# A change to a kernel

A Trainium2 kernel in raw Bass. Each change is traced through the code before it is run; then its result is given, and at the end why.

## The inputs

The reference program's inputs, by name, type and shape:

~~~text
x: float32 [32, 256, 256]
cond_1024: float32 [32, 256]
ctx_1024: float32 [32, 256, 256]
L0_xcond_W_mod: float32 [256, 1536]
L0_xcond_b_mod: float32 [1536]
L0_xcond_W_qkv: float32 [256, 768]
L0_xcond_b_qkv: float32 [768]
L0_xcond_W_proj: float32 [256, 256]
L0_xcond_b_proj: float32 [256]
L0_xcond_W_qc: float32 [256, 256]
L0_xcond_b_qc: float32 [256]
L0_xcond_W_kvc: float32 [256, 512]
L0_xcond_b_kvc: float32 [512]
L0_xcond_W_cproj: float32 [256, 256]
L0_xcond_b_cproj: float32 [256]
L0_xcond_W_mlp1: float32 [256, 1024]
L0_xcond_b_mlp1: float32 [1024]
L0_xcond_W_mlp2: float32 [1024, 256]
L0_xcond_b_mlp2: float32 [256]
~~~

## The kernel

This version passes the check below. Parts that the changes do not touch are left out, as marked.

~~~python
from contextlib import ExitStack
import concourse.bass as bass
from concourse import mybir
F32 = mybir.dt.float32
F16 = mybir.dt.float16
ALU = mybir.AluOpType
ACT = mybir.ActivationFunctionType
AX_X = mybir.AxisListType.X
P = 128
LN_EPS = 1e-6
TILES = 16
SHIFT_UNIT = 64.0
# ... lines 13 to 35 left out
BANK = {
# ... lines 37 to 39 left out
AHEAD = {
# ... lines 41 to 54 left out
    31: {"max_cross": 2, "exp_cross": 8, "k": -1, "k_hi": -1, "r_back_self": 1, "qc_lo": 1, "normc": 4,
        "split_cross": 2, "m_cross": 3, "m_copy_cross": 4, "o_gather_cross": 7, "o_recip_cross": 8,
        "o_norm_cross": 2, "o_hi_cross": 2, "cproj": -4, "x3": -10, "ln3": -9, "norm3": -8, "t3": -8, "t3_hi": -8,
        "t3_lo": -8, "xm": -8, "mlp1_0": -8, "mlp1_1": -8, "mlp1_2": -8, "mlp1_3": -8, "gelu": -8, "g_hi_0": -4,
        "g_hi_1": -4, "g_hi_2": -2, "g_hi_3": -2, "g_lo_0": 2, "g_lo_1": 2, "g_lo_2": 2, "g_lo_3": 1, "mlp2_1": 1,
        "mlp2_2": 3, "mlp2_3": -4, "y": -2, "y_add": -2, "store": -1},
}
# ... lines 62 to 70 stand in the diff
    def __init__(self, n):
        self.n, self.pair, self.u = n, n // 2, n % 2
def moment(step, n):
    lag, half, slot = PLAN[step]
    return ((n + lag) * 2 + half) * TILES + slot - AHEAD.get(n, {}).get(step, 0)
# ... lines 76 to 100 left out
        for bank in set(BANK.values()):
# ... lines 102 to 105 left out
        self.last = max(max(at for _, at in self.steps), max(self.av))
def block_kernel(nc, x, cond, ctx_in, W_mod, b_mod, W_qkv, b_qkv, W_proj, b_proj, W_qc, b_qc, W_kvc, b_kvc,
                 W_cproj, b_cproj, W_mlp1, b_mlp1, W_mlp2, b_mlp2, out):
    NB, T, D = x.shape
    F = W_mlp1.shape[1]
    C, FC = D // P, F // P
    NH = 16
    HD = D // NH
    assert (NB, T, D, HD, C, FC) == (32, 256, 256, 16, 2, 8)
    PAIRS = NH // 2
    KINDS = ("self", "cross")
# ... lines 117 to 120 left out
    with ExitStack() as stack:
# ... lines 122 to 125 left out
        def sem(name):
            return stack.enter_context(nc.semaphore(name))
        def sems(name):
            return [sem(f"{name}_{u}") for u in range(2)]
        max_ps, exp_ps, o_ps, dense_ps = psum("max_ps", 2), psum("exp_ps", 2), psum("o_ps", 1), psum("dense_ps", 3)
# ... lines 131 to 134 left out
        w_hi = {n: sb(f"{n}_hi", [P, *s], F16) for n, s in w_shapes.items()}
        w_lo = {n: sb(f"{n}_lo", [P, *s], F16) for n, s in w_shapes.items()}
        ident = sb("ident", [P, P])
        ident16 = sb("ident16", [P, P], F16)
# ... lines 139 to 141 left out
        cols_a_all = sb("cols_a_all", [P, NB, 6])
# ... lines 143 to 149 left out
        X3 = sb("X3", [P, 2, D])
        Y = sb("Y", [P, 2, D])
# ... lines 152 to 160 left out
        rows_b = sb("rows_b", [P, 2, 2, D])
# ... lines 162 to 164 left out
        V = {k: sb(f"V_{k}", [P, 2, 2, NH, 2 * HD]) for k in KINDS}
# ... lines 166 to 170 left out
        o_sb = {k: sb(f"o_sb_{k}", [P, 2, C * T]) for k in KINDS}
        o_n = {k: sb(f"o_n_{k}", [P, C, T]) for k in KINDS}
        o_d = {k: sb(f"o_d_{k}", [P, 32]) for k in KINDS}
        o_r = {k: sb(f"o_r_{k}", [P, 32]) for k in KINDS}
        o_rb = {k: sb(f"o_rb_{k}", [P, C, T]) for k in KINDS}
        ot = {k: sb(f"ot_{k}", [P, 2, C, T], F16) for k in KINDS}
        G = sb("G", [P, FC, T])
        g_split = sb("g_split", [P, 2, FC, T], F16)
# ... lines 179 to 183 left out
        ready = {n: sem(f"ready_{n}") for n in BANK}
        taken = {n: sem(f"taken_{n}") for n in BANK}
        max_ready = {k: sem(f"max_ready_{k}") for k in KINDS}
        max_taken = {k: sem(f"max_taken_{k}") for k in KINDS}
        exp_ready = {k: sem(f"exp_ready_{k}") for k in KINDS}
        exp_taken = {k: sem(f"exp_taken_{k}") for k in KINDS}
        av_done = {k: sem(f"av_done_{k}") for k in KINDS}
        mh_step = {k: sem(f"mh_step_{k}") for k in KINDS}
        o_copied = {k: sem(f"o_copied_{k}") for k in KINDS}
        o_recip = {k: sem(f"o_recip_{k}") for k in KINDS}
        o_mult = {k: sem(f"o_mult_{k}") for k in KINDS}
        ot_hi, ot_lo = ({k: sem(f"{n}_{k}") for k in KINDS} for n in ("ot_hi", "ot_lo"))
        stats_done, mv_done = ({k: sem(f"{n}_{k}") for k in LN} for n in ("stats", "mv"))
        norm_step = {k: sem(f"norm_step_{k}") for k in LN}
# ... lines 198 to 204 stand in the diff
        mrow_in = {k: sems(f"mrow_{k}") for k in KINDS}
        o_n_in, o_d_in, r_out, o_rb_in = (
            {k: sems(f"{n}_{k}") for k in KINDS} for n in ("o_n_in", "o_d_in", "r_out", "o_rb_in"))
        bias_in, cond_in, late_in = sem("bias_in"), sem("cond_in"), sem("late_in")
        mod_in, mod_rest_in, b_mod_in = sem("mod_in"), sem("mod_rest_in"), sem("b_mod_in")
        w_in = [sem(f"w_in_{i}") for i in range(4)]
        w_hi_done, w_lo_done, mlp2_lo_done = sem("w_hi_done"), sem("w_lo_done"), sem("mlp2_lo_done")
# ... lines 212 to 223 stand in the diff
        def dmas(b, n):
            return (b.pair + 1) * (16 * n)
        def wait_dmas_before(eng, pair_of_sems, b, n):
            if b.n == 0:
                return
            eng.wait_ge(pair_of_sems[1 - b.u], dmas(Batch(b.n - 1), n))
# ... lines 230 to 234 left out
        stage = {"qkv": flat(probs)[:, 0:C * 3 * D], "proj": flat(probs)[:, C * 3 * D:C * 4 * D], "mlp1": flat(G),
                 "kvc": flat(o_sb["self"]), "qc": flat(o_n["self"]), "cproj": flat(o_n["cross"]),
                 "mlp2": g_split[:].rearrange("p s f t -> p (s f t)").bitcast(F32)}
        staged = {n: t.rearrange("p (k n) -> p k n", k=w_shapes[n][0]) for n, t in stage.items()}
        W_ORDER = ("qkv", "mlp1", "kvc", "proj", "qc", "cproj", "mlp2")
        w_wait = {"qkv": (0, 16), "mlp1": (1, 16), "kvc": (2, 64), "proj": (2, 64), "qc": (2, 64), "cproj": (2, 64),
                  "mlp2": (3, 16)}
# ... lines 242 to 248 stand in the diff
        PLAIN_COLS = {"qkv": slice(2 * D, 3 * D), "qc": None, "kvc": slice(D, 2 * D)}
        def w_parts(name, w):
            parts = []
# ... lines 252 to 262 left out
        MOD = room[0:NB, 0:6 * D]
        b_mod_rows = flat(probs)[0:NB, C * 4 * D:C * 4 * D + 6 * D]
        room2 = k_stack["cross"][:].rearrange("p u a b -> p (u a b)").bitcast(F32)
        cnd, cexp, cden, crec = (room2[0:NB, i * D:(i + 1) * D] for i in range(4))
        csil, v_bias = room2[0:NB, 4 * D:5 * D], room2[0:NB, 5 * D:6 * D]
        wm = V["self"][:].rearrange("p u t h d -> p (u t h d)")
        wm2 = V["cross"][:].rearrange("p u t h d -> p (u t h d)")
# ... lines 270 to 272 left out
        cT = sb("cT", [P, C, NB])
        shT = sb("shT", [P, 2, 4, NB], F16)
# ... lines 275 to 277 left out
        b_qk_col = sb("b_qk_col", [P, 2 * C])
        b_m1_col = sb("b_m1_col", [P, FC])
        b_kvc_col = sb("b_kvc_col", [P, 2 * C])
        def three(eng, dst, a_hi, a_lo, b_hi, b_lo, first=True, last=True):
            eng.matmul(dst, a_hi, b_hi, start=first, stop=False)
            eng.matmul(dst, a_hi, b_lo, start=False, stop=False)
            return eng.matmul(dst, a_lo, b_hi, start=False, stop=last)
# ... lines 285 to 287 left out
        def _(sp):
# ... lines 289 to 322 left out
            def sp_wait(s, value):
                if value > 0:
                    sp.wait_ge(s, value)
# ... lines 326 to 339 left out
            def do_stack(b, n):
# ... lines 341 to 346 left out
                for sign, parts in ((1, (1, 2) if n[0] == "q" else (0, 1)), (0, (0,) if n[0] == "q" else (2,))):
                    sp_wait(hi_done[n] if sign else taken[n], b.n + 1)
                    stack_of = (q_stack if n[0] == "q" else k_stack)[kind]
                    for part in parts:
                        for ab in range(2):
                            at = 64 * ab + HD * part
                            nc.sync.dma_start(stack_of[at:at + HD, b.u], split[n][64 * ab:64 * ab + 64, sign]
                                              ).then_inc(stacked[n][b.u], 16)
            def mrow(b, kind):
                sp_wait(taken[f"m_{kind}"], b.n + 1)
# ... lines 357 to 362 stand in the diff
                    sp.wait_ge(w_lo_done, w_turn("qc" if kind == "self" else "cproj"))
                sp_wait(o_copied[kind], b.n * 4 + 4)
                nc.sync.dma_start(o_d[kind][:], o_sb[kind][1:P:32].rearrange("p g (a e) -> p (g a) e", e=32)
                                  ).then_inc(o_d_in[kind][b.u], 16)
                sp_wait(ot_lo[kind], b.n)
                for g in range(2):
                    nc.sync.dma_start(o_n[kind][64 * g:64 * g + 64], o_sb[kind][0:P:2, g]
                                      ).then_inc(o_n_in[kind][b.u], 16)
# ... lines 371 to 374 left out
            def r_fetch(b, kind):
                sp_wait(r_out[kind][b.u], dmas(b, 1))
                sp_wait(o_mult[kind], b.n)
                for g in range(2):
                    rows = r_dram[kind][b.u, :, g]
                    (j_step, j_n), (e_step, e_n) = [tuple(v) for v in rows.ap]
                    nc.sync.dma_start(o_rb[kind][64 * g:64 * g + 64],
# ... lines 382 to 387 stand in the diff
            def at(slot, due):
                if due("rows_out"):
                    rows_out()
# ... lines 391 to 405 left out
                for n in split:
                    if (b := due(f"stack_{n}")):
# ... lines 408 to 448 stand in the diff
                    for c in range(C):
                        mm = pe.matmul(exp_ps[0:NB, i], cT[:, c], (wm, wm2)[c][:, (i + 1) * 2 * D:(i + 2) * 2 * D],
                                       start=c == 0, stop=c == C - 1)
                mm.then_inc(pe_set, 1)
            def mod_turn():
                pe.wait_ge(dve_set, dve_value["mod_add"])
                for i in range(2 * C):
                    mm = pe.transpose(o_ps[:, 0, i * NB:(i + 1) * NB], MOD[:, 3 * D + i * P:3 * D + (i + 1) * P],
                                      ident[0:NB, 0:NB])
                mm.then_inc(pe_set, 1)
            def shift():
# ... lines 460 to 476 left out
            def row_c():
# ... lines 478 to 480 left out
                for c in range(C):
                    mm = three(pe, exp_ps[0:NB, 1, 0:D], vcT[:, 0, c], vcT[:, 1, c], w_hi["cproj"][:, c],
                               w_lo["cproj"][:, c], c == 0, c == C - 1)
                mm.then_inc(pe_set, 1)
            def gate():
                pe.wait_ge(dve_set, dve_value["row_v_out"])
                pe.wait_ge(w_lo_done, w_turn("proj"))
                for c in range(C):
                    mm = three(pe, o_ps[0:NB, 0, D:2 * D], vbT[:, 0, c], vbT[:, 1, c], w_hi["proj"][:, c],
                               w_lo["proj"][:, c], c == 0, c == C - 1)
                mm.then_inc(pe_set, 1)
            def tenant(b, unit):
                if (prev := line.tenant_before.get((unit, b.n))):
                    pe.wait_ge(taken[prev[0]], prev[1] + 1)
                return dense_ps[:, BANK[unit]]
            def turn(b, unit, k):
# ... lines 497 to 503 stand in the diff
                mm.then_inc(ready[unit], 1)
            def features_out(b, unit, src, name, col):
                if b.n == 0:
                    pe.wait_ge(w_lo_done, w_turn(name))
                ps = tenant(b, unit)
                for m in range(2):
                    for c in range(C):
                        w = slice(col + m * P, col + (m + 1) * P)
                        mm = three(pe, ps[:, m * T:(m + 1) * T], w_hi[name][:, c, w], w_lo[name][:, c, w],
                                   src[:, 0, c], src[:, 1, c], c == 0, c == C - 1)
                mm.then_inc(ready[unit], 1)
            def tokens_out(b, unit, src, name, col):
                if b.n == 0:
                    pe.wait_ge(w_lo_done, w_turn(name))
                ps = tenant(b, unit)
                for t in range(2):
                    tok = slice(t * P, (t + 1) * P)
                    for c in range(C):
                        mm = three(pe, ps[:, t * D:(t + 1) * D], src[:, 0, c, tok], src[:, 1, c, tok],
                                   w_hi[name][:, c, col:col + D], w_lo[name][:, c, col:col + D], c == 0, c == C - 1)
                mm.then_inc(ready[unit], 1)
            def turn_maxima(b, kind):
                pe.wait_ge(mh_step[kind], b.n * 2 + 2)
                ps = tenant(b, f"m_{kind}")
                for qt in range(2):
                    mm = pe.transpose(ps[:, 0:P].bitcast(F16)[:, qt * P:(qt + 1) * P],
                                      mh_wide[kind][:, 32 * qt:32 * qt + P], ident16[:])
                mm.then_inc(ready[f"m_{kind}"], 1)
            def mlp2_part(b, part):
                t, half = part // 2, part % 2
# ... lines 534 to 546 stand in the diff
                p = t // 2
                if t == 0:
                    for n in (("q", "k") if kind == "self" else ("qc", "kc")):
                        pe.wait_ge(stacked[n][b.u], dmas(b, STACK_DMAS[n]))
                    if kind == "self" and b.n == 0:
                        pe.wait_ge(dve_set, 3)
# ... lines 553 to 556 left out
                for qt in range(2):
                    for ab in range(2):
                        rows = slice(64 * ab, 64 * ab + PART)
                        mm = pe.matmul(max_ps[:, ab, qt * T:(qt + 1) * T], q_stack[kind][rows, b.u, p, qt * P:(qt + 1) * P],
# ... lines 561 to 580 left out
            def values(kind, b, g):
# ... lines 582 to 588 left out
                elif (prev := line.exp_before.get((kind, b.n))):
                    pe.wait_ge(o_copied[prev[0]], prev[1] * 4 + 4)
                for kt in range(2):
                    for j in range(4):
                        tile = 4 * g + j
                        mm = pe.matmul(o_ps[32 * j:32 * j + 32, 0, (g % 2) * T:(g % 2 + 1) * T],
                                       V[kind][:, b.u, kt, 4 * g + j], probs[:, tile % 8, kt * T:(kt + 1) * T],
                                       start=kt == 0, stop=kt == 1, tile_position=(0, 32 * j),
# ... lines 597 to 602 stand in the diff
                    mod_turn()
                if due("shift"):
                    shift()
                if due("row_v"):
                    row_v()
                if due("row_c"):
                    row_c()
# ... lines 610 to 658 left out
        def _(act):
            def split_weight(name):
                s, value = w_wait[name]
                act.wait_ge(w_in[s], value)
                for src, dst, scale in w_parts(name, w_hi[name]):
                    last = nc.scalar.activation(dst, src, ACT.Copy, scale=scale)
                last.then_inc(w_hi_done, 1)
            act.wait_ge(cond_in, 16)
            nc.scalar.activation(cexp, cnd, ACT.Exp, scale=-1.0).then_inc(act_set, 1)
            for n in range(2):
                for a in range(2):
# ... lines 670 to 676 stand in the diff
                wait_count(act, ready[reader], b.n)
                if scales is None:
                    last = nc.scalar.activation(xt[k][:, 0].rearrange("p c t -> p (c t)"), bank(unit), ACT.Copy)
                else:
                    for c in range(C):
                        last = nc.scalar.activation(xt[k][:, 0, c], bank(unit)[:, c * T:(c + 1) * T], ACT.Copy,
                                                    scale=scales[c])
                last.then_inc(hi_done[unit], 1)
            def bank(unit):
                return dense_ps[:, BANK[unit]]
# ... lines 687 to 693 left out
            def keep_values(b, unit, kind):
# ... lines 695 to 698 left out
                nc.scalar.activation(V[kind][:, b.u].rearrange("p t h (e n) -> p (t h) e n", n=2)[:, :, :, 0],
                                     bank(unit).rearrange("p (h e) -> p h e", e=HD), ACT.Copy).then_inc(taken[unit], 1)
            def gelu_hi(b, i):
                act.wait_ge(taken[f"mlp1_{i}"], b.n + 1)
                if i == 0:
                    if b.n == 0:
                        act.wait_ge(mlp2_lo_done, 1)
# ... lines 706 to 712 stand in the diff
                    kind, b, t = e
                    if t % 4 == 0:
                        if t >= 8:
                            act.wait_ge(av_done[kind], b.n * 4 + t // 4 - 1)
                        elif (prev := line.exp_before.get((kind, b.n))):
# ... lines 718 to 722 left out
                if (v := line.av.get(slot)):
                    kind, b, g = v
                    act.wait_ge(av_done[kind], b.n * 4 + g + 1)
                    if g == 0:
                        if kind == "self" and b.n == 0:
                            act.wait_ge(w_lo_done, w_turn("kvc"))
                        wait_dmas_before(act, o_d_in[kind], b, 1)
                        wait_dmas_before(act, o_n_in[kind], b, 2)
# ... lines 731 to 737 stand in the diff
                if (b := due("tc_hi")):
                    turn_hi(b, "tc", "c", None)
                if (b := due("kc_hi")):
                    if b.n == 0:
                        act.wait_ge(dve_set, dve_value["columns"])
# ... lines 743 to 749 left out
                if (b := due("gelu")):
                    nc.scalar.activation(gelu_primer[:], neg_half[:, 0:1], ACT.Gelu_apprx_tanh)
                    wait_count(act, g_lo, b.n * 4)
                    for i in range(4):
                        act.wait_ge(ready[f"mlp1_{i}"], b.n + 1)
                        for m in range(2):
                            f = 2 * i + m
                            last = nc.scalar.activation(G[:, f], bank(f"mlp1_{i}")[:, m * T:(m + 1) * T],
# ... lines 758 to 770 stand in the diff
                if (b := due("v_hi")):
                    keep_values(b, "v", "self")
                if (b := due("t2_hi")):
# ... lines 774 to 778 left out
        def _(dve):
# ... lines 780 to 784 left out
            def then(ins):
                links[0] += 1
                ins.then_inc(chain, 1)
                dve.wait_ge(chain, links[0])
            then(nc.vector.tensor_scalar_add(cden, cexp, 1.0))
            then(nc.vector.reciprocal(crec, cden))
            nc.vector.tensor_tensor(csil, cnd, crec, ALU.mult).then_inc(dve_set, 1)
            dve.wait_ge(pe_set, 1)
            nc.vector.tensor_copy(cT[:].rearrange("p c b -> p (c b)"), dense_ps[:, 0, 0:C * NB]).then_inc(dve_set, 1)
            def split_weight(name):
                dve.wait_ge(w_hi_done, w_turn(name))
                for (src, dst, scale), (_, hi, _) in zip(w_parts(name, w_lo[name]), w_parts(name, w_hi[name])):
# ... lines 797 to 818 stand in the diff
                    part = slice((i + 1) * 2 * D, (i + 2) * 2 * D)
                    last = nc.vector.tensor_tensor(MOD[:, part], exp_ps[0:NB, i], b_mod_rows[:, part], ALU.add)
                last.then_inc(dve_set, 1)
            def shift_split():
                dve.wait_ge(pe_set, pe_value["mod_turn"])
                turned = o_ps[:, 0, 0:4 * NB].rearrange("p (i c b) -> p i c b", i=2, c=C)
                nc.vector.tensor_copy(shT[:, 0, 2:4], turned[:, 0]).then_inc(dve_set, 1)
# ... lines 826 to 829 left out
            def columns():
# ... lines 831 to 855 left out
                nc.vector.tensor_tensor(bc_row, exp_ps[0:NB, 1, 0:D], b_rows["cproj"], ALU.add)
                nc.vector.tensor_tensor(gb_m, MOD[:, 5 * D:6 * D], b_rows["mlp2"], ALU.mult).then_inc(dve_set, 1)
# ... lines 858 to 861 left out
            def bank(unit):
                return dense_ps[:, BANK[unit]]
# ... lines 864 to 883 left out
            def project_lo(b, n, biases):
                dve.wait_ge(hi_done[n], b.n + 1)
                for c in range(C):
                    last = nc.vector.scalar_tensor_tensor(out=split[n][:, 0, c], in0=bank(n)[:, c * T:(c + 1) * T],
# ... lines 888 to 890 left out
            def split_maxima(b, kind):
                wait_count(dve, ready[f"m_{kind}"], b.n)
                dve.wait_ge(max_taken[kind], (b.n + 1) * TILES)
                view = mh[kind].rearrange("p q a s r -> p (q a) s r")
                top = mx[kind][:].rearrange("p q a r -> p (q a) r")
                nc.vector.tensor_scalar_mul(view[:, :, 0], top, -1.0 / SHIFT_UNIT).then_inc(mh_step[kind], 1)
                dve.wait_ge(mh_step[kind], b.n * 2 + 1)
# ... lines 898 to 906 stand in the diff
                    shift_split()
                if due("columns"):
                    columns()
                if due("shift_out"):
                    shift_out()
                if due("row_v_out"):
                    row_v_out()
# ... lines 914 to 925 left out
                if (m := line.max.get(slot)):
                    kind, b, t = m
                    dve.wait_ge(max_ready[kind], b.n * TILES + t + 2)
                    nc.vector.tensor_reduce(mx[kind][:, :, :, t // 2].rearrange("p q a -> p a q"),
                                            max_ps[:].rearrange("p a (q k) -> p a q k", q=2), AX_X, ALU.max
                                            ).then_inc(max_taken[kind], 2)
                if (b := due("ln1")):
# ... lines 933 to 943 stand in the diff
                if (b := due("x3")):
                    dve.wait_ge(ready["cproj"], b.n + 1)
                    dve.wait_ge(xc_done, b.n + 1)
                    wait_count(dve, y_done, b.n)
                    nc.vector.tensor_tensor(X3[:].rearrange("p t d -> p (t d)"), bank("cproj"),
                                            XC[:, b.u].rearrange("p t d -> p (t d)"), ALU.add).then_inc(taken["cproj"], 1)
# ... lines 950 to 958 left out
                if (b := due("x2")):
# ... lines 960 to 962 left out
                    nc.vector.tensor_tensor(X2[:, b.u], bank("proj").rearrange("p (t d) -> p t d", t=2),
                                            rows_a[:, b.u, 0:1].to_broadcast([P, 2, D]), ALU.mult).then_inc(taken["proj"], 1)
                if (b := due("ln2")):
                    dve.wait_ge(x2_done, b.n + 1)
                    statistics(b, "2", X2[:, b.u])
                if (b := due("t1_lo")):
                    turn_lo(b, "t1", "1", [cols_a_all[:, b.n, 4 + c:5 + c] for c in range(C)])
                if (b := due("q_lo")):
# ... lines 971 to 982 stand in the diff
                    project_lo(b, "qc", [cols_c[:, c:c + 1] for c in range(C)])
                if (b := due("lnc")):
                    dve.wait_ge(c_in[b.u], dmas(b, 1))
# ... lines 986 to 988 left out
        def _(pool):
            nc.gpsimd.memset(ident[:], 0.0).then_inc(ident_zero, 1)
            pool.wait_ge(ident_zero, 1)
# ... lines 992 to 998 stand in the diff
            def v_ones_set():
                pool.wait_ge(pe_set, pe_value["mod_rest"])
                for kind in KINDS:
                    last = nc.gpsimd.memset(V[kind][:], 1.0)
                last.then_inc(v_ones, 1)
            def lo_mlp2():
                pool.wait_ge(w_hi_done, len(W_ORDER))
                nc.gpsimd.tensor_tensor(w_lo["mlp2"][:], staged["mlp2"], w_hi["mlp2"][:], ALU.subtract
                                        ).then_inc(mlp2_lo_done, 1)
# ... lines 1008 to 1010 left out
            def normalise(b, k, src):
# ... lines 1012 to 1019 left out
                for t in range(2):
                    last = nc.gpsimd.tensor_scalar(xn[k][:, t], src[:, t], nm[k][:, t:t + 1], rs[k][:, t:t + 1],
                                                   ALU.add, ALU.mult)
                last.then_inc(norm_step[k], 1)
            def at(slot, due):
                if due("v_ones"):
                    v_ones_set()
                if due("lo_mlp2"):
                    lo_mlp2()
# ... lines 1029 to 1035 stand in the diff
                if (b := due("norm1")):
                    normalise(b, "1", X[:, b.u])
                if (b := due("xr")):
                    pool.wait_ge(rows_a_in[b.u], dmas(b, 1))
                    wait_count(pool, x2_done, b.n)
                    nc.gpsimd.tensor_tensor(XR[:], X[:, b.u], rows_a[:, b.u, 1:2].to_broadcast([P, 2, D]), ALU.add
# ... lines 1042 to 1052 left out
                if (b := due("xm")):
                    pool.wait_ge(taken["cproj"], b.n + 1)
                    pool.wait_ge(rows_b_in[b.u], dmas(b, 1))
                    pool.wait_ge(norm_step["3"], b.n * 3 + 3)
                    nc.gpsimd.tensor_tensor(X3[:], X3[:], rows_b[:, b.u, 1:2].to_broadcast([P, 2, D]), ALU.add
# ... lines 1058 to 1069 stand in the diff
                if (b := due("norm2")):
                    normalise(b, "2", X2[:, b.u])
                if (b := due("normc")):
# ... lines 1073 to 1090 left out
~~~

## The check

Each version is built for the chip and then run in the instruction-level simulator with its race detector on. The run must end, and the outputs must be finite and agree with the reference within bounds. A version can fail by a data race, a semaphore race, a deadlock, NaN or inf, wrong values, a read of memory that it has not written, or a refusal by the build. The simulator fills memory that was never written with NaN and refuses most reads of bytes that still belong to an earlier tile.

## Change 1, to the kernel above

~~~diff
--- before.py
+++ after.py
@@ -62,9 +62,10 @@
 PE_ORDER = ("m_self", "m_cross", "qc", "cproj", "tc", "kc", "t3", "mlp1_0", "mlp1_1", "mlp1_2", "mlp1_3", "vc", "t1",
             "proj", "mlp2", "q", "k", "v", "t2")
 AV_AFTER = 6
-FOLD = {"hi_mlp1": -25, "hi_kvc": -13, "hi_proj": -12, "hi_qc": -12, "hi_cproj": -12, "hi_mlp2": -4,
+FOLD = {"mod_0": -43, "mod_0_out": -43, "mod_0_turn": -42, "mod_0_split": -42, "hi_qkv": -44, "lo_qkv": -41,
+        "q_bias": -30, "q_bias_out": -30, "hi_mlp1": -25, "hi_kvc": -13, "hi_proj": -12, "hi_qc": -12, "hi_cproj": -12, "hi_mlp2": -4,
         "lo_mlp1": -10, "lo_kvc": -9, "lo_proj": -8, "lo_qc": -8, "lo_cproj": -7, "lo_mlp2": 1,
-        "mod_rest": -29, "mod_add": -29, "mod_turn": -25, "shift_split": -23, "columns": -9,
+        "mod_rest": -41, "mod_add": -29, "mod_turn": -25, "shift_split": -23, "columns": -9,
         "shift": -4, "shift_out": -4, "row_v": -3, "row_v_out": -2, "row_c": -3, "row_c_out": -2, "gate": -1, "gate_out": -1,
         "rows_out": 0, "row_back": 1, "k_ones": 33, "v_ones": -25}
 class Batch:
@@ -198,7 +199,7 @@
         hi_done = {n: sem(f"hi_{n}") for n in ("t1", "t2", "tc", "t3", "q", "k", "qc", "kc")}
         g_hi, g_lo = sem("g_hi"), sem("g_lo")
         xr_done, xc_done, xm_done = sem("xr_done"), sem("xc_done"), sem("xm_done")
-        x2_done, y_done = sem("x2_done"), sem("y_done")
+        x2_done, y_done, half_ready = sem("x2_done"), sem("y_done"), sem("half_ready")
         x_in, c_in, stored = sems("x_in"), sems("c_in"), sems("stored")
         rows_a_in, rows_b_in = sems("rows_a_in"), sems("rows_b_in")
         stacked = {n: sems(f"stacked_{n}") for n in split}
@@ -212,12 +213,13 @@
         zeroed, ident_zero, ident_made, v_ones = sem("zeroed"), sem("ident_zero"), sem("ident_made"), sem("v_ones")
         k_ones, rows_stored, bc_in = sem("k_ones"), sem("rows_stored"), sem("bc_in")
         pe_set, dve_set, act_set = sem("pe_set"), sem("dve_set"), sem("act_set")
-        pe_value = {n: i for i, n in enumerate(("mod_rest", "mod_turn", "shift", "row_v", "row_c", "gate"), 5)}
+        pe_value = {n: i for i, n in enumerate(("mod_0", "mod_0_turn", "mod_rest", "q_bias", "mod_turn", "shift", "row_v", "row_c", "gate"), 2)}
         dve_value = {n: i for i, n in enumerate((
-            "mod_add", "shift_hi", "shift_split", "columns", "v_bias", "shift_out", "row_v_hi", "row_v_out", "row_c_out",
-            "gate_out"), 7)}
+            "mod_0_out", "shift_0_hi", "mod_0_split", "q_bias_out", "mod_add", "shift_hi", "shift_split", "columns", "v_bias", "shift_out", "row_v_hi", "row_v_out", "row_c_out",
+            "gate_out"), 3)}
         for order in (tuple(pe_value), tuple(n for n in dve_value if n in FOLD)):
             assert [FOLD[n] for n in order] == sorted(FOLD[n] for n in order)
+        LAST = NB - 1
         QKV_OF = {"q": "self", "k": "self", "qc": "cross", "kc": "cross"}
         STACK_DMAS = {"q": 6, "k": 6, "qc": 6, "kc": 6}
         PART = 3 * HD
@@ -242,7 +244,7 @@
         def w_turn(name):
             return W_ORDER.index(name) + 1
         for part in ("hi", "lo"):
-            order = [FOLD[f"{part}_{n}"] for n in W_ORDER[1:]]
+            order = [FOLD[f"{part}_{n}"] for n in W_ORDER]
             assert order[:-1] == sorted(order[:-1])
         assert FOLD["hi_mlp2"] >= FOLD["hi_cproj"]
         STACKED_COLS = {"qkv": [(0, HD ** -0.5), (D, 1.0)], "qc": [(0, HD ** -0.5)], "kvc": [(0, 1.0)]}
@@ -357,6 +359,16 @@
                 for ab in range(2):
                     nc.sync.dma_start(q_stack[kind][64 * ab + PART:64 * ab + PART + 2, b.u],
                                       mt[kind][16 * ab:16 * ab + 16]).then_inc(mrow_in[kind][b.u], 16)
+            def o_gather_last(b, kind):
+                sp_wait(ot_lo[kind], b.n)
+                sp_wait(o_mult[kind], b.n)
+                for c in range(C):
+                    sp_wait(o_copied[kind], b.n * 4 + 2 * c + 2)
+                    for g in range(2):
+                        nc.sync.dma_start(o_rb[kind][64 * g:64 * g + 64, c], o_sb[kind][1:P:2, g, c * T:(c + 1) * T]
+                                          ).then_inc(o_n_in[kind][b.u], 16)
+                        nc.sync.dma_start(o_n[kind][64 * g:64 * g + 64, c], o_sb[kind][0:P:2, g, c * T:(c + 1) * T]
+                                          ).then_inc(o_n_in[kind][b.u], 16)
             def o_gather(b, kind):
                 sp_wait(o_recip[kind], b.n)
                 if b.n == 0:
@@ -382,6 +394,12 @@
                                       bass.AP(tensor=rows.tensor, offset=rows.offset,
                                               ap=[[j_step, j_n], [0, HD], [e_step, e_n]])).then_inc(o_rb_in[kind][b.u], 16)
             def store(b):
+                if b.n == LAST:
+                    for t in range(2):
+                        sp_wait(y_done, b.n + 1 + t)
+                        nc.sync.dma_start(out[b.n:b.n + 1, t * P:(t + 1) * P].rearrange("a p d -> p (a d)"), Y[:, t]
+                                          ).then_inc(stored[b.u], 16)
+                    return
                 sp_wait(y_done, b.n + 1)
                 nc.sync.dma_start(out[b.n:b.n + 1].rearrange("a (t p) d -> p (a t) d", p=P), Y[:]
                                   ).then_inc(stored[b.u], 16)
@@ -408,41 +426,48 @@
                         do_stack(b, n)
                 for kind in KINDS:
                     if (b := due(f"o_gather_{kind}")):
-                        o_gather(b, kind)
-                    if (b := due(f"r_out_{kind}")):
+                        (o_gather_last if kind == "cross" and b.n == LAST else o_gather)(b, kind)
+                    if (b := due(f"r_out_{kind}")) and not (kind == "cross" and b.n == LAST):
                         r_store(b, kind)
-                    if (b := due(f"r_back_{kind}")):
+                    if (b := due(f"r_back_{kind}")) and not (kind == "cross" and b.n == LAST):
                         r_fetch(b, kind)
                 if (b := due("store")):
                     store(b)
             slots(at)
             for u in range(2):
-                sp.wait_ge(stored[u], 16 * NB // 2)
+                sp.wait_ge(stored[u], 16 * NB // 2 + 16 * (u == LAST % 2))
         @block.tensor
         def _(pe):
-            pe.wait_ge(ident_made, 1)
+            def fill(bank, count):
+                for _ in range(count):
+                    pe.matmul(bank[:, 0:P], ident16[:], ident16[:], start=True, stop=True)
+            pe.wait_ge(ident_made, 2)
+            fill(o_ps[:, 0], 36)
             pe.wait_ge(dve_set, 1)
             for c in range(C):
                 mm = pe.transpose(dense_ps[:, 0, c * NB:(c + 1) * NB], csil[:, c * P:(c + 1) * P], ident[0:NB, 0:NB])
             mm.then_inc(pe_set, 1)
-            pe.wait_ge(dve_set, 2)
-            pe.wait_ge(mod_in, 16 * 2)
-            for c in range(C):
-                mm = pe.matmul(max_ps[0:NB, 0], cT[:, c], (wm, wm2)[c][:, 0:2 * D], start=c == 0, stop=c == C - 1)
-            mm.then_inc(pe_set, 1)
-            pe.wait_ge(dve_set, 3)
-            for i in range(2 * C):
-                mm = pe.transpose(dense_ps[:, 1, i * NB:(i + 1) * NB], MOD[:, i * P:(i + 1) * P], ident[0:NB, 0:NB])
-            mm.then_inc(pe_set, 1)
-            pe.wait_ge(dve_set, 5)
-            pe.wait_ge(w_lo_done, w_turn("qkv"))
             sh = lambda part, lo, c: shT[:, lo, 2 * part + c]
-            for m in range(2 * C):
+            def mod_0():
+                pe.wait_ge(dve_set, 2)
+                pe.wait_ge(mod_in, 16 * 2)
                 for c in range(C):
-                    w = slice(m * P, (m + 1) * P)
-                    mm = three(pe, dense_ps[:, 0, m * NB:(m + 1) * NB], w_hi["qkv"][:, c, w], w_lo["qkv"][:, c, w],
-                               sh(0, 0, c), sh(0, 1, c), c == 0, c == C - 1)
-            mm.then_inc(pe_set, 1)
+                    mm = pe.matmul(max_ps[0:NB, 0], cT[:, c], (wm, wm2)[c][:, 0:2 * D], start=c == 0, stop=c == C - 1)
+                mm.then_inc(pe_set, 1)
+            def mod_0_turn():
+                pe.wait_ge(dve_set, 3)
+                for i in range(2 * C):
+                    mm = pe.transpose(dense_ps[:, 1, i * NB:(i + 1) * NB], MOD[:, i * P:(i + 1) * P], ident[0:NB, 0:NB])
+                mm.then_inc(pe_set, 1)
+            def q_bias():
+                pe.wait_ge(dve_set, 5)
+                pe.wait_ge(w_lo_done, w_turn("qkv"))
+                for m in range(2 * C):
+                    for c in range(C):
+                        w = slice(m * P, (m + 1) * P)
+                        mm = three(pe, dense_ps[:, 0, m * NB:(m + 1) * NB], w_hi["qkv"][:, c, w], w_lo["qkv"][:, c, w],
+                                   sh(0, 0, c), sh(0, 1, c), c == 0, c == C - 1)
+                mm.then_inc(pe_set, 1)
             def mod_rest():
                 pe.wait_ge(mod_rest_in, 16 * 2)
                 for i in range(2):
@@ -497,7 +522,7 @@
                 pe.wait_ge(norm_step[k], b.n * 3 + 3)
                 ps = tenant(b, unit)
                 if unit == "t1" and b.n == 0:
-                    pe.wait_ge(dve_set, 6)
+                    pe.wait_ge(dve_set, 5)
                 for c in range(C):
                     for t in range(2):
                         mm = pe.transpose(ps[:, c * T + t * P:c * T + (t + 1) * P], xn[k][:, t, c * P:(c + 1) * P], ident[:])
@@ -534,13 +559,17 @@
                 if part == 0:
                     if b.n == 0:
                         pe.wait_ge(mlp2_lo_done, 1)
+                    pe.wait_ge(g_lo, b.n * 4 + 2)
+                    tenant(b, "mlp2")
+                if part == 1:
                     pe.wait_ge(g_lo, b.n * 4 + 4)
-                    tenant(b, "mlp2")
                 ps = dense_ps[:, BANK["mlp2"]]
                 tok = slice(t * P, (t + 1) * P)
                 for f in range(half * FC // 2, (half + 1) * FC // 2):
                     mm = three(pe, ps[:, t * D:(t + 1) * D], g_split[:, 0, f, tok], g_split[:, 1, f, tok],
                                w_hi["mlp2"][:, f], w_lo["mlp2"][:, f], f == 0, f == FC - 1)
+                if part == 1 and b.n == LAST:
+                    mm.then_inc(half_ready, 1)
                 if part == 3:
                     mm.then_inc(ready["mlp2"], 1)
             def maxima(kind, b, t):
@@ -597,6 +626,12 @@
                                        skip_group_check=True)
                 mm.then_inc(av_done[kind], 1)
             def at(slot, due):
+                if due("mod_0"):
+                    mod_0()
+                if due("mod_0_turn"):
+                    mod_0_turn()
+                if due("q_bias"):
+                    q_bias()
                 if due("mod_rest"):
                     mod_rest()
                 if due("mod_turn"):
@@ -670,7 +705,6 @@
                     for c in range(C):
                         nc.scalar.dma_start(b_qk_col[64 * a:64 * a + 64, n * C + c:n * C + c + 1], stacked_bias(b_qkv, n * D, a, c)
                                             ).then_inc(bias_in, 16)
-            split_weight("qkv")
             def turn_hi(b, unit, k, scales):
                 act.wait_ge(ready[unit], b.n + 1)
                 reader = {"1": "v", "2": "qc", "c": "vc", "3": "mlp1_3"}[k]
@@ -706,7 +740,7 @@
                     wait_count(act, ready["mlp2"], b.n)
                 nc.scalar.activation(g_split[:, 0, 2 * i:2 * i + 2], G[:, 2 * i:2 * i + 2], ACT.Copy).then_inc(g_hi, 1)
             def at(slot, due):
-                for name in W_ORDER[1:]:
+                for name in W_ORDER:
                     if due(f"hi_{name}"):
                         split_weight(name)
                 if (e := line.exp.get(slot)):
@@ -731,7 +765,7 @@
                     cols = slice((g % 2) * T, (g % 2 + 1) * T)
                     nc.scalar.activation(o_sb[kind][:, g % 2, (g // 2) * T:(g // 2 + 1) * T], o_ps[:, 0, cols], ACT.Copy).then_inc(o_copied[kind], 1)
                 for kind in KINDS:
-                    if (b := due(f"o_hi_{kind}")):
+                    if (b := due(f"o_hi_{kind}")) and not (kind == "cross" and b.n == LAST):
                         act.wait_ge(o_mult[kind], b.n + 1)
                         wait_count(act, ready["proj" if kind == "self" else "cproj"], b.n)
                         nc.scalar.activation(ot[kind][:, 0], o_n[kind][:], ACT.Copy).then_inc(ot_hi[kind], 1)
@@ -758,13 +792,15 @@
                                                         ACT.Gelu_apprx_tanh, bias=cols_b_all[:, b.n, C + f:C + f + 1])
                         last.then_inc(taken[f"mlp1_{i}"], 1)
                 for i in range(4):
-                    if (b := due(f"g_hi_{i}")):
+                    if (b := due(f"g_hi_{i}")) and b.n < LAST - 1:
                         gelu_hi(b, i)
                 if (b := due("t1_hi")):
                     if b.n == 0:
-                        act.wait_ge(dve_set, 6)
+                        act.wait_ge(dve_set, 5)
                     turn_hi(b, "t1", "1", [cols_a_all[:, b.n, 4 + c:5 + c] for c in range(C)])
                 if (b := due("q_hi")):
+                    if b.n == 0:
+                        act.wait_ge(dve_set, 6)
                     project_hi(b, "q", [cols_a_all[:, b.n, c:c + 1] for c in range(C)])
                 if (b := due("k_hi")):
                     project_hi(b, "k", [cols_a_all[:, b.n, C + c:C + c + 1] for c in range(C)])
@@ -797,22 +833,25 @@
                     last = nc.vector.scalar_tensor_tensor(out=dst, in0=src, scalar=scale, in1=hi,
                                                           op0=ALU.mult, op1=ALU.subtract)
                 last.then_inc(w_lo_done, 1)
-            dve.wait_ge(pe_set, 2)
-            dve.wait_ge(b_mod_in, 16)
-            nc.vector.tensor_tensor(MOD[:, 0:2 * D], max_ps[0:NB, 0], b_mod_rows[:, 0:2 * D], ALU.add).then_inc(dve_set, 1)
-            dve.wait_ge(pe_set, 3)
-            turned = dense_ps[:, 1, 0:4 * NB].rearrange("p (i c b) -> p i c b", i=2, c=C)
-            nc.vector.tensor_copy(shT[:, 0, 0:2], turned[:, 0]).then_inc(dve_set, 1)
-            dve.wait_ge(dve_set, 4)
-            nc.vector.tensor_tensor(shT[:, 1, 0:2], turned[:, 0], shT[:, 0, 0:2], ALU.subtract).then_inc(dve_set, 1)
-            nc.vector.tensor_scalar_add(cols_a_all[:, :, 4:6].rearrange("p b c -> p c b"), turned[:, 1], 1.0)
-            split_weight("qkv")
-            dve.wait_ge(bias_in, 16 * 8)
-            then(nc.vector.tensor_scalar_mul(b_qk_col[:, 0:C], b_qk_col[:, 0:C], HD ** -0.5))
-            dve.wait_ge(pe_set, 4)
-            for m in range(2 * C):
-                last = nc.vector.tensor_scalar_add(cols_a_all[:, :, m], dense_ps[:, 0, m * NB:(m + 1) * NB], b_qk_col[:, m:m + 1])
-            last.then_inc(dve_set, 1)
+            def mod_0_out():
+                dve.wait_ge(pe_set, 2)
+                dve.wait_ge(b_mod_in, 16)
+                nc.vector.tensor_tensor(MOD[:, 0:2 * D], max_ps[0:NB, 0], b_mod_rows[:, 0:2 * D], ALU.add).then_inc(dve_set, 1)
+            def mod_0_split():
+                dve.wait_ge(pe_set, 3)
+                turned = dense_ps[:, 1, 0:4 * NB].rearrange("p (i c b) -> p i c b", i=2, c=C)
+                nc.vector.tensor_scalar_add(cols_a_all[:, :, 4:6].rearrange("p b c -> p c b"), turned[:, 1], 1.0)
+                nc.vector.tensor_copy(shT[:, 0, 0:2], turned[:, 0]).then_inc(dve_set, 1)
+                dve.wait_ge(dve_set, 4)
+                nc.vector.tensor_tensor(shT[:, 1, 0:2], turned[:, 0], shT[:, 0, 0:2], ALU.subtract).then_inc(dve_set, 1)
+            def q_bias_out():
+                dve.wait_ge(bias_in, 16 * 8)
+                then(nc.vector.tensor_scalar_mul(b_qk_col[:, 0:C], b_qk_col[:, 0:C], HD ** -0.5))
+                dve.wait_ge(pe_set, pe_value["q_bias"])
+                for m in range(2 * C):
+                    last = nc.vector.tensor_scalar_add(cols_a_all[:, :, m], dense_ps[:, 0, m * NB:(m + 1) * NB],
+                                                       b_qk_col[:, m:m + 1])
+                last.then_inc(dve_set, 1)
             def mod_add():
                 dve.wait_ge(pe_set, pe_value["mod_rest"])
                 for i in range(2):
@@ -898,9 +937,15 @@
                 nc.vector.scalar_tensor_tensor(out=view[:, :, 1], in0=top, scalar=-1.0 / SHIFT_UNIT, in1=view[:, :, 0],
                                                op0=ALU.mult, op1=ALU.subtract).then_inc(mh_step[kind], 1)
             def at(slot, due):
-                for name in W_ORDER[1:-1]:
+                for name in W_ORDER[:-1]:
                     if due(f"lo_{name}"):
                         split_weight(name)
+                if due("mod_0_out"):
+                    mod_0_out()
+                if due("mod_0_split"):
+                    mod_0_split()
+                if due("q_bias_out"):
+                    q_bias_out()
                 if due("mod_add"):
                     mod_add()
                 if due("shift_split"):
@@ -933,11 +978,20 @@
                     dve.wait_ge(x_in[b.u], dmas(b, 1))
                     statistics(b, "1", X[:, b.u])
                 for kind in KINDS:
-                    if (b := due(f"o_recip_{kind}")):
+                    if (b := due(f"o_recip_{kind}")) and kind == "cross" and b.n == LAST:
+                        dve.wait_ge(ready["cproj"], b.n)
+                        for c in range(C):
+                            dve.wait_ge(o_n_in[kind][b.u], b.pair * 16 * 2 + 16 * 4 * (c + 1))
+                            then(nc.vector.reciprocal(o_rb[kind][:, c], o_rb[kind][:, c]))
+                            then(nc.vector.tensor_tensor(o_n[kind][:, c], o_n[kind][:, c], o_rb[kind][:, c], ALU.mult))
+                            then(nc.vector.tensor_copy(ot[kind][:, 0, c], o_n[kind][:, c]))
+                            last = nc.vector.tensor_tensor(ot[kind][:, 1, c], o_n[kind][:, c], ot[kind][:, 0, c], ALU.subtract)
+                        last.then_inc(ot_lo[kind], 1)
+                    elif b:
                         dve.wait_ge(o_d_in[kind][b.u], dmas(b, 1))
                         wait_dmas_before(dve, r_out[kind], b, 1)
                         nc.vector.reciprocal(o_r[kind][:], o_d[kind][:]).then_inc(o_recip[kind], 1)
-                    if (b := due(f"o_lo_{kind}")):
+                    if (b := due(f"o_lo_{kind}")) and not (kind == "cross" and b.n == LAST):
                         dve.wait_ge(ot_hi[kind], b.n + 1)
                         nc.vector.tensor_tensor(ot[kind][:, 1], o_n[kind][:], ot[kind][:, 0], ALU.subtract
                                                 ).then_inc(ot_lo[kind], 1)
@@ -971,12 +1025,32 @@
                     project_lo(b, "q", [cols_a_all[:, b.n, c:c + 1] for c in range(C)])
                 if (b := due("k_lo")):
                     project_lo(b, "k", [cols_a_all[:, b.n, C + c:C + c + 1] for c in range(C)])
-                if (b := due("y")):
+                if (b := due("y")) and b.n == LAST:
+                    dve.wait_ge(rows_b_in[b.u], dmas(b, 1))
+                    wait_dmas_before(dve, stored, b, 1)
+                    dve.wait_ge(xm_done, b.n + 1)
+                    for t in range(2):
+                        dve.wait_ge(half_ready if t == 0 else ready["mlp2"], 1 if t == 0 else b.n + 1)
+                        then(nc.vector.tensor_tensor(Y[:, t], bank("mlp2")[:, t * D:(t + 1) * D], rows_b[:, b.u, 0], ALU.mult))
+                        nc.vector.tensor_tensor(Y[:, t], Y[:, t], X3[:, t], ALU.add).then_inc(y_done, 1)
+                elif b:
                     dve.wait_ge(ready["mlp2"], b.n + 1)
                     dve.wait_ge(rows_b_in[b.u], dmas(b, 1))
                     wait_dmas_before(dve, stored, b, 1)
                     nc.vector.tensor_tensor(Y[:], bank("mlp2").rearrange("p (t d) -> p t d", t=2),
                                             rows_b[:, b.u, 0:1].to_broadcast([P, 2, D]), ALU.mult).then_inc(taken["mlp2"], 1)
+                for i in range(4):
+                    if (b := due(f"g_hi_{i}")) and b.n >= LAST - 1:
+                        dve.wait_ge(taken[f"mlp1_{i}"], b.n + 1)
+                        if i == 0:
+                            dve.wait_ge(ready["mlp2"], b.n)
+                            dve.wait_ge(g_hi, b.n * 4)
+                            dve.wait_ge(g_lo, b.n * 4)
+                        nc.vector.tensor_copy(g_split[:, 0, 2 * i:2 * i + 2], G[:, 2 * i:2 * i + 2]).then_inc(g_hi, 1)
+                    if (b := due(f"g_lo_{i}")) and b.n >= LAST - 1:
+                        dve.wait_ge(g_hi, b.n * 4 + i + 1)
+                        nc.vector.tensor_tensor(g_split[:, 1, 2 * i:2 * i + 2], G[:, 2 * i:2 * i + 2],
+                                                g_split[:, 0, 2 * i:2 * i + 2], ALU.subtract).then_inc(g_lo, 1)
                 if (b := due("t2_lo")):
                     turn_lo(b, "t2", "2", None)
                 if (b := due("qc_lo")):
@@ -992,7 +1066,7 @@
             nc.gpsimd.affine_select(out=ident[:], in_=ident[:], compare_op=ALU.not_equal, fill=1.0, base=0,
                                     pattern=[[-1, P]], channel_multiplier=1).then_inc(ident_made, 1)
             pool.wait_ge(ident_made, 1)
-            nc.gpsimd.tensor_copy(ident16[:], ident[:])
+            nc.gpsimd.tensor_copy(ident16[:], ident[:]).then_inc(ident_made, 1)
             nc.gpsimd.memset(neg_half[:], -0.5)
             pool.wait_ge(dve_set, 2)
             nc.gpsimd.memset(k_stack["self"][:], SHIFT_UNIT).then_inc(zeroed, 1)
@@ -1029,7 +1103,7 @@
                 if due("k_ones"):
                     k_ones_set()
                 for kind in KINDS:
-                    if (b := due(f"o_norm_{kind}")):
+                    if (b := due(f"o_norm_{kind}")) and not (kind == "cross" and b.n == LAST):
                         pool.wait_ge(o_n_in[kind][b.u], dmas(b, 2))
                         pool.wait_ge(o_rb_in[kind][b.u], dmas(b, 2))
                         nc.gpsimd.tensor_tensor(o_n[kind][:], o_n[kind][:], o_rb[kind][:], ALU.mult).then_inc(o_mult[kind], 1)
@@ -1058,12 +1132,12 @@
                                             ).then_inc(xm_done, 1)
                 if (b := due("norm3")):
                     normalise(b, "3", X3)
-                if (b := due("y_add")):
+                if (b := due("y_add")) and b.n < LAST:
                     pool.wait_ge(taken["mlp2"], b.n + 1)
                     pool.wait_ge(xm_done, b.n + 1)
                     nc.gpsimd.tensor_tensor(Y[:], Y[:], X3[:], ALU.add).then_inc(y_done, 1)
                 for i in range(4):
-                    if (b := due(f"g_lo_{i}")):
+                    if (b := due(f"g_lo_{i}")) and b.n < LAST - 1:
                         pool.wait_ge(g_hi, b.n * 4 + i + 1)
                         nc.gpsimd.tensor_tensor(g_split[:, 1, 2 * i:2 * i + 2], G[:, 2 * i:2 * i + 2],
                                                 g_split[:, 0, 2 * i:2 * i + 2], ALU.subtract).then_inc(g_lo, 1)
~~~

### Trace

1. Hunks in order.
- FOLD gains mod_0, mod_0_out, mod_0_turn, mod_0_split, hi_qkv, lo_qkv, q_bias, q_bias_out. mod_rest moves from -29 to -41.
- New semaphore half_ready. pe_value and dve_value gain the set-up names in front, mod_rest goes from 5 to 4 in pe_value, and LAST = 31. The weight order assert now covers qkv.
- SP: o_gather_last (o_rb, o_n, o_n_in), a split last store (Y, stored), r_out and r_back skipped for cross 31, and a larger final stored wait.
- PE: a fill into o_ps, ident_made 2, set-up turned into slot functions, t1 waits dve_set 5, mlp2 waits split, half_ready on part 1.
- ACT: qkv split moved into slots, o_hi skipped for cross 31, g_hi skipped for 30 and 31, t1_hi waits 5, q_hi waits 6.
- DVE: set-up moved into slots, new last-batch normalisation, new last y, g_hi and g_lo for batches 30 and 31.
- Pool: ident16 copy increments ident_made. o_norm, y_add and g_lo are skipped where DVE took over.

2. Numbering. pe_set: the csil transpose gives 1, then mod_0 2, mod_0_turn 3, mod_rest 4, q_bias 5, mod_turn 6. FOLD values are -43, -42, -41, -30, -25, -4, -3, -3, -1, which are sorted. dve_set: csil 1, cT 2, mod_0_out 3, the shT copy 4, the subtract 5, q_bias_out 6, mod_add 7. FOLD values are -43, -42, -30, -29, -23, -9, -4, -2, -2, -1, sorted. The hi order is -44, -25, -13, -12, -12, -12 and the lo order is -41, -10, -9, -8, -8, -7, so the asserts hold.

3. Does set-up deadlock? PE mod_0 waits dve_set 2, given in the DVE preamble. mod_0_out waits pe_set 2. mod_0_turn waits 3, and mod_0_split waits pe_set 3. lo_qkv at -41 waits w_hi_done 1 from ACT slot -44. q_bias at -30 waits dve_set 5 and w_lo_done 1. q_bias_out waits pe_set 5. The printed chain goes forward only.

4. Are cols_a_all readers covered? Columns 4:6 are written before the instructions that give dve_set 4 and 5, and t1_hi waits 5. DVE's t1_lo comes after ACT's t1_hi. Columns 0 to 3 are complete at 6, and q_hi waits 6. max_ps is guarded by `pe.wait_ge(dve_set, 3)`. The first bank 0 tenant against q_bias_out's read depends on BANK and PLAN, whose lines are left out, so nothing is claimed there.

5. Fill. ident16 is written by `tensor_copy(...).then_inc(ident_made, 1)` and PE waits 2. Operands are fp16 in SBUF and the output is 128 columns in o_ps, one bank. Later PE writes follow in program order, which the Trainium skill's tensor engine page gives for matmuls.

6. y_done now has two incrementers. Pool reaches 31 with batch 30. DVE's x3 of batch 31 does `wait_count(dve, y_done, b.n)`, value 31, and xm_done 32 follows from it. DVE's two increments to 32 and 33 therefore come after Pool's last. The store waits 32 then 33, and stored[1] ends at 256 + 16 = 272, which the last wait names. This closes.

7. g_hi and g_lo for batch 30: DVE waits g_hi 120 and g_lo 120 before its first increment, so ACT's and Pool's are done. Reuse of g_split is held by ready["mlp2"] 30. PE part 0 reads f 0..3 after g_lo 122, and part 1 reads f 4..7 after 124. Is there a self-wait, g_lo_i or y ahead of g_hi_i on DVE? PLAN is left out, so this stays undecided.

8. o_gather_last, batch 31, u = 1, pair = 15. SP waits ot_lo 31 and o_mult 31, so batch 30's readers of o_n and o_rb are finished. For c = 0 it waits o_copied 126: ACT copies g = 0, 1 fill columns 0:T in both halves. For c = 1 it waits 128. Odd partitions hold the denominators, since V is memset to 1.0 and keep_values overwrites only index 0 of the last pair. Each partition slice steps in dim 0. Sources and destinations are [64, 256]. Values are right if the data has landed.

9. Does the waiting match? Each c issues four DMAs, all `.then_inc(o_n_in[kind][b.u], 16)`. The start value after batch 29 is dmas = 15 * 32 = 480. DVE waits `b.pair * 16 * 2 + 16 * 4 * (c + 1)`, that is 544 for c = 0 and 608 for c = 1. Can c = 1's DMAs already be adding when DVE waits for 544? Between the two groups SP waits only for o_copied 128, an ACT event. Nothing makes SP wait for 544, and nothing makes the c = 1 DMAs wait for DVE. Eight DMAs may be in flight on one semaphore, able to add 128 in total, of which 64 satisfies the wait.

10. Could queue order save this? The Trainium skill's DMA page says completion is not FIFO per issuing engine. It also warns that two DMAs in flight on one semaphore let an earlier threshold pass on the later one's engine completions, before the earlier data has all landed. So 544 can be met with part of c = 0 still missing, and `reciprocal(o_rb[kind][:, 0])` then reads unlanded bytes. The printed code elsewhere separates such counts: mod_in and mod_rest_in, w_in[0..3], one semaphore per parity, with printed waits at a group's full count. The second wait, 608, is a full count and is sound.

11. Correction to step 8: "right if landed" holds for c = 1 only; c = 0 has no sound guarantee.

12. The remaining part of that DVE block: ready["cproj"] 31 frees ot, the in-place steps are chained by `then`, and ot_lo reaches 32. PE's cproj wait lines are left out.

13. Last y. PE part 1 (t = 0, second half) increments half_ready, then parts 2 and 3 write `ps[:, D:2D]` of dense_ps[:, BANK["mlp2"]]. After half_ready 1, DVE reads `bank("mlp2")[:, 0:D]`. D = 256, so both halves make 512 fp32, one 2 KiB bank on the same quadrants. No printed wait holds parts 2 and 3 behind the DVE read. The Trainium skill's PSUM page says a TensorE write and a VectorE read in one bank and quadrant collide even at disjoint columns. This is a second fault, a possible bank conflict later in the run.

14. Weighing. Step 9's wait is ambiguous on the order the code establishes, whatever the timing of a run. It belongs to cross attention of batch 31, before that batch's mlp2, so it is met before step 13's bank overlap. The remaining doubt is whether the detector treats one queue's DMAs as ordered. If it does, the bank overlap is next. The forecast is a semaphore race on o_n_in["cross"][1] at the wait for 544.

Verdict before the run: it fails with a semaphore race (chance of passing: 27 in 100).

### Result

The version failed with a semaphore race.

~~~text
SemaphoreRace: SP (I-2529) increments semaphore 213:o_n_in_cross_1 from 544 to 560 and is not ordered after DVE (I-26525)'s wait for it >= 544, which can be met by SP (I-2524) (incremented it to 496), SP (I-2525) (incremented it to 512), SP (I-2526) (incremented it to 528), SP (I-2527) (incremented it to 544) and also by SP (I-2525) (incremented it to 512), SP (I-2526) (incremented it to 528), SP (I-2527) (incremented it to 544) and this update: on hardware the wait may pass after either.
~~~

## Trying a fix

Step 9 found it: SP's I-2524 to I-2527 are c = 0's four DMAs, I-2529 belongs to c = 1, and DVE's I-26525 waits for 544. Each group needs its own semaphore; `o_rb_in["cross"][1]` is free in batch 31 and also stands at 480.

~~~diff
--- before.py
+++ after.py
@@ -367,7 +367,7 @@
                     for g in range(2):
                         nc.sync.dma_start(o_rb[kind][64 * g:64 * g + 64, c], o_sb[kind][1:P:2, g, c * T:(c + 1) * T]
-                                          ).then_inc(o_n_in[kind][b.u], 16)
+                                          ).then_inc((o_n_in, o_rb_in)[c][kind][b.u], 16)
                         nc.sync.dma_start(o_n[kind][64 * g:64 * g + 64, c], o_sb[kind][0:P:2, g, c * T:(c + 1) * T]
-                                          ).then_inc(o_n_in[kind][b.u], 16)
+                                          ).then_inc((o_n_in, o_rb_in)[c][kind][b.u], 16)
             def o_gather(b, kind):
                 sp_wait(o_recip[kind], b.n)
@@ -982,5 +982,5 @@
                         dve.wait_ge(ready["cproj"], b.n)
                         for c in range(C):
-                            dve.wait_ge(o_n_in[kind][b.u], b.pair * 16 * 2 + 16 * 4 * (c + 1))
+                            dve.wait_ge((o_n_in, o_rb_in)[c][kind][b.u], b.pair * 16 * 2 + 16 * 4)
                             then(nc.vector.reciprocal(o_rb[kind][:, c], o_rb[kind][:, c]))
                             then(nc.vector.tensor_tensor(o_n[kind][:, c], o_n[kind][:, c], o_rb[kind][:, c], ALU.mult))
~~~

Both semaphores start batch 31 at 480, and each group adds 64, so 544 is a full count on each. SP's wait for `o_mult` 31 puts the new increments after Pool's earlier `o_rb_in` waits, and no semaphore is added. What remains is step 13's bank overlap, which a detector going by bytes would pass, and a possible self-wait of DVE on `g_hi` or `g_lo`, undecided without PLAN. A pass is likely. Chance of passing: 77 in 100.

The patched version failed with a data race.

~~~text
PsumBankConflict: PSUM bank conflict (core 0): DVE READ(dense_ps) and the earlier PE WRITE(dense_ps) both use PSUM bank 6, partitions 0-31, and nothing orders them: the earlier instruction is PE instruction #13068 and engine DVE is only synchronized with PE instructions through #13048. Two engines may not access one 2048-byte PSUM bank within the same 32-partition quadrant at the same time, reads included and whether or not their bytes overlap (here partitions 0-127 on PE and 0-127 on DVE): the bank is one single-ported RAM per partition and the hardware does not arbitrate. On trn2 the NEFF runs to completion and NRT reports TRAINIUM_NC_ERROR_TYPE_PSUM_COLLISION (NRT_EXEC_COMPLETED_WITH_ERR, code 1004), a colliding read can return corrupted data and a colliding Activation or DVE write is mostly dropped; measured for every pairing of a PE write, an Activation read or write and a DVE read or write in one block, clean across quadrants and across banks. Order the two with a semaphore wait, or put them on different banks. (neuron-cc's scheduler fences such pairs, in a pass concourse does 
~~~

### A second try, on top of the first

The first fault is gone: the run reports no semaphore race, and a fault that it hid now shows. It is likely step 13's. The names are cut from the message's end, and BANK is left out, but `psum` sizes 2, 2, 1, 3 make bank 6 index 1 of `dense_ps`. PE #13068 comes twenty after #13048, the last one DVE is synchronized with; parts 2 and 3 issue 24 matmuls after `half_ready`. They write the columns from D on while DVE, released by `mm.then_inc(half_ready, 1)`, reads the first D of that bank. The repair must separate the halves by bank. Waiting for `ready["mlp2"]` would undo the early half, so batch 31's second half goes to `o_ps`, idle once `o_copied["cross"]` is 128.

~~~diff
--- before.py
+++ after.py
@@ -565,4 +565,7 @@
                     pe.wait_ge(g_lo, b.n * 4 + 4)
                 ps = dense_ps[:, BANK["mlp2"]]
+                if t == 1 and b.n == LAST:
+                    pe.wait_ge(o_copied["cross"], b.n * 4 + 4)
+                    ps = o_ps[:, 0]
                 tok = slice(t * P, (t + 1) * P)
                 for f in range(half * FC // 2, (half + 1) * FC // 2):
@@ -1032,5 +1035,6 @@
                     for t in range(2):
                         dve.wait_ge(half_ready if t == 0 else ready["mlp2"], 1 if t == 0 else b.n + 1)
-                        then(nc.vector.tensor_tensor(Y[:, t], bank("mlp2")[:, t * D:(t + 1) * D], rows_b[:, b.u, 0], ALU.mult))
+                        half = bank("mlp2") if t == 0 else o_ps[:, 0]
+                        then(nc.vector.tensor_tensor(Y[:, t], half[:, t * D:(t + 1) * D], rows_b[:, b.u, 0], ALU.mult))
                         nc.vector.tensor_tensor(Y[:, t], Y[:, t], X3[:, t], ALU.add).then_inc(y_done, 1)
                 elif b:
~~~

After `half_ready` PE writes only `o_ps` for this product, so DVE's early read has the `dense_ps` bank to itself. The wait for 128 covers ACT's last read of `o_ps`, and batch 31's mlp2 depends on its cross attention, so `values` is over. DVE reads `o_ps` after `ready["mlp2"]` 32. No space or semaphore is added. The risk is that the conflict lies elsewhere, or that left-out lines use `o_ps` late. Chance of passing: 86 in 100.

The patched version passed the check.

The run confirms that both faults are gone from the check; the patched version was not run on a chip. The patch cures them and keeps the early first half of both the gather and `Y`. Two sentences of the tries are too strict: a group need not have its own semaphore, and the halves need not be separated by bank. The DMAs of c = 1 could instead be ordered after DVE's wait or after c = 0's increments, and PE could hold part 2 until DVE has read the first half. The second try's bank index rested on the left-out BANK and on allocation order.

## Why change 1 failed

Step 10's rule decides the first fault: an intermediate count on a shared semaphore does not show which DMAs have landed while increments that the wait did not count, and that are ordered neither after the wait nor after the counted increments, can be in flight. Here c = 1's increments are ordered neither after DVE's wait nor after c = 0's increments. Before the change, the printed waits on `o_n_in` named full counts. On a chip `reciprocal` and the multiply could take unlanded bytes; that is not run. The second rule is order by bank and quadrant; before, DVE read mlp2 only after `ready["mlp2"]`, given by part 3.

The trace in hindsight. The forecast was right. Steps 9 and 10 decided it. The result settles step 14's doubt for this wait: the checker does not take the increments of one queue's DMAs on one semaphore as landing in order. Step 13's bank overlap was not in that first report; it showed once the semaphore race was mended, as step 14 expected. The patched version does not have it: parts 2 and 3 of batch 31 write `o_ps[:, 0]`, and DVE reads the second half there. Step 7's open question about a self-wait on DVE is answered by the pass. Step 6 leaned on `wait_count`, whose body is left out, and step 4's order of t1_lo after t1_hi also rests on left-out lines. Step 11's correction misreads step 8: "right if the data has landed" holds for both groups, and what c = 0 lacks is the guarantee that its data has landed.

To carry over. When a change splits one group of DMAs so that a consumer can start on the first part, check whether the later part's increments to the same semaphore can be in flight at the intermediate wait; each part needs its own semaphore, or the later increments must be ordered after that wait or after the increments that it counts. When it splits a PSUM result the same way, check that the later part is not still being written to the bank and quadrant that the consumer reads.
